# A change to a kernel

A Trainium2 kernel in Tile for eight cores. Each change is traced through the code before it is run; then its result is given, and at the end why.

## The inputs

From the reference program:

~~~python
kernel_name = 'mk_seq_postln_d1_jaxref_r8_59decb'
_drawn_inputs = setup_float32
def setup_float32(seed: int=0):
    np.random.seed(seed)
    _w = jnp.asarray
    def _L0_attn_setup():
        import jax, jax.numpy as jnp
        import numpy as np
        B, T, D = (2, 256, 512)
        H, KVH = (32, 8)
        HD = D // H
        key = jax.random.key(0)
        ks = jax.random.split(key, 5)
        s = 0.02
        return {'x': jax.random.normal(ks[0], (B, T, D), dtype=jnp.float32), 'Wq': jax.random.normal(ks[1], (D, D), dtype=jnp.float32) * s, 'bq': jnp.zeros((D,), dtype=jnp.float32), 'Wk': jax.random.normal(ks[2], (D, KVH * HD), dtype=jnp.float32) * s, 'bk': jnp.zeros((KVH * HD,), dtype=jnp.float32), 'Wv': jax.random.normal(ks[3], (D, KVH * HD), dtype=jnp.float32) * s, 'bv': jnp.zeros((KVH * HD,), dtype=jnp.float32), 'Wo': jax.random.normal(ks[4], (D, D), dtype=jnp.float32) * s, 'bo': jnp.zeros((D,), dtype=jnp.float32)}
    _L0_attn_in = _L0_attn_setup()
    def _L0_ffn_setup():
        import jax, jax.numpy as jnp
        import numpy as np
        HIDDEN = 512
        INTER = 1376
        def _ternary_quantize(w):
            scale = jnp.mean(jnp.abs(w))
            return jnp.clip(jnp.round(w / scale), -1.0, 1.0) * scale
        key = jax.random.key(0)
        kx, kg, ku, kd = jax.random.split(key, 4)
        x = jax.random.normal(kx, (2, 256, HIDDEN), dtype=jnp.float32)
        w_gate = _ternary_quantize(jax.random.normal(kg, (INTER, HIDDEN), dtype=jnp.float32) * 0.02)
        w_up = _ternary_quantize(jax.random.normal(ku, (INTER, HIDDEN), dtype=jnp.float32) * 0.02)
        w_down = _ternary_quantize(jax.random.normal(kd, (HIDDEN, INTER), dtype=jnp.float32) * 0.02)
        return {'x': x, 'w_gate': w_gate, 'w_up': w_up, 'w_down': w_down}
    _L0_ffn_in = _L0_ffn_setup()
    _d = {'L0_attn_x': _L0_attn_in['x'], 'L0_attn_Wq': _L0_attn_in['Wq'], 'L0_attn_bq': _L0_attn_in['bq'], 'L0_attn_Wk': _L0_attn_in['Wk'], 'L0_attn_bk': _L0_attn_in['bk'], 'L0_attn_Wv': _L0_attn_in['Wv'], 'L0_attn_bv': _L0_attn_in['bv'], 'L0_attn_Wo': _L0_attn_in['Wo'], 'L0_attn_bo': _L0_attn_in['bo'], 'L0_ffn_w_gate': _L0_ffn_in['w_gate'], 'L0_ffn_w_up': _L0_ffn_in['w_up'], 'L0_ffn_w_down': _L0_ffn_in['w_down']}
    _x0 = _d['L0_attn_x']
    _d['L0_attn_x'] = jax.random.normal(jax.random.fold_in(jax.random.key(0), 1), (4, 256, 512), dtype=_x0.dtype)
    del _x0
    return _d
def setup_float32(seed=0):
    import zlib
    import numpy as np
    out = dict(_drawn_inputs(seed))
    spreads = {'L0_attn_bq': (0.0, 0.8),
     'L0_attn_bk': (0.0, 0.8),
     'L0_attn_bv': (0.0, 0.1),
     'L0_attn_bo': (0.0, 0.1)}
    factors = {'L0_attn_Wq': 8.0, 'L0_attn_Wk': 8.0}
    for name, (base, spread) in spreads.items():
        noise = np.random.default_rng([zlib.crc32(name.encode()), seed]).standard_normal(out[name].shape)
        drawn = base * np.exp(spread * noise) if base else spread * noise
        out[name] = jnp.asarray(drawn.astype(out[name].dtype))
    for name, factor in factors.items():
        out[name] = (out[name] * factor).astype(out[name].dtype)
    return out
def setup_inputs():
    return {k: jnp.asarray(v).astype(jnp.bfloat16) for k, v in setup_float32(0).items()}
~~~

## The kernel

This version passes the check below.

~~~python
from concourse import mybir
import concourse.bass as bass
from concourse.replica_groups import PhysicalAddress, get_dma_mask_from_physical, logical_to_physical_core_id
A = mybir.ActivationFunctionType
ALU = mybir.AluOpType
AX = mybir.AxisListType
BF = mybir.dt.bfloat16
F32 = mybir.dt.float32
I8 = mybir.dt.int8
I16 = mybir.dt.int16
NEG = -1.0e30
EPS = 1e-5
C = 0.5 - 2.0 ** -16
ALL = ("core_a", "core_b", "hbm")
def input_shard_spec():
    return {
        "L0_attn_x": (("core_a", "core_b"), None, None),
        "L0_ffn_w_gate": (ALL, None),
        "L0_ffn_w_up": (ALL, None),
        "L0_ffn_w_down": (ALL, None),
    }
def route(arm, rank):
    chip = arm.logical - arm.logical % 8
    phys = logical_to_physical_core_id(chip + rank, arm.node_id_4)
    return PhysicalAddress.from_phys(phys), get_dma_mask_from_physical(arm.pa.phys, phys)
class InOrder:
    def __init__(self, tc, eng):
        self.tc, self.eng = tc, eng
    def __getattr__(self, name):
        fn = getattr(self.eng, name)
        def call(*args, **kw):
            return self.tc.keep_in_program_order(fn(*args, **kw))
        return call
def kernel(tc, ins, outs):
    nc = tc.nc
    x = ins["L0_attn_x"]
    out = outs[0]
    sp, pe, act, dve, pool = (InOrder(tc, e) for e in (nc.sync, nc.tensor, nc.scalar, nc.vector, nc.gpsimd))
    with tc.sbuf_pool(name="sb", bufs=1) as sb, tc.psum_pool(name="ps", bufs=1) as ps:
        def psa(name, dt=F32, shape=(128, 512)):
            return ps.tile(list(shape), dt, name=name, tag="a", bufs=3)
        def psb(name, dt=F32, shape=(128, 512)):
            return ps.tile(list(shape), dt, name=name, tag="b", bufs=1)
        def psd(name, dt=F32, shape=(128, 2, 512)):
            return ps.tile(list(shape), dt, name=name, tag="d", bufs=1)
        def psc(name, dt=F32, shape=(128, 512)):
            return ps.tile(list(shape), dt, name=name, tag="c", bufs=2)
        zz = sb.tile([128, 128], BF, name="zz")
        dve.memset(zz[:], 0.0)
        brow = sb.tile([128, 1024], BF, name="brow")
        dve.tensor_copy(out=brow[:].rearrange("p (a c) -> p a c", c=128),
                        in_=zz[:].unsqueeze(1).broadcast_to([128, 8, 128]))
        wide = sb.tile([128, 384], BF, name="wide")
        dve.memset(wide[:], 0.0)
        ident = wide[:, 128:256]
        ones = sb.tile([128, 256], BF, name="ones")
        dve.memset(ones[:], 1.0)
        mske = sb.tile([128, 2], F32, name="mske")
        dve.memset(mske[:, 0:1], 0.0)
        dve.memset(mske[:, 1:2], 0.25)
        for T in range(4):
            dve.memset(mske[32 * T:32 * T + 16, 0:1], 0.25)
            dve.memset(mske[32 * T:32 * T + 16, 1:2], 0.0)
        epsc = sb.tile([128, 1], F32, name="epsc")
        dve.memset(epsc[:], EPS)
        pid_dv = nc.vector.partition_id()
        pid_pe = nc.tensor.partition_id()
        ppe = nc.tensor.snap(pid_pe % 2)
        xt = sb.tile([128, 2, 512], BF, name="xt")
        xv = x[0].rearrange("(t p) d -> t p d", p=128)
        sp.dma_start(out=xt[:, 0], in_=xv[0])
        act.dma_start(out=xt[:, 1], in_=xv[1])
        warm = sb.tile([128, 1], F32, name="warm")
        act.activation(out=warm[:], in_=zz[:, 0:1], func=A.Exp)
        wk = sb.tile([128, 4, 128], BF, name="wk")
        sp.dma_start(out=wk[:], in_=ins["L0_attn_Wk"].rearrange("(p k) c -> p k c", k=4))
        wq = sb.tile([128, 2, 2, 512], BF, name="wq")
        wqv = ins["L0_attn_Wq"].rearrange("(p h k) c -> h p k c", h=2, k=2)
        sp.dma_start(out=wq[:, 0], in_=wqv[0])
        sp.dma_start(out=wq[:, 1], in_=wqv[1])
        wv = sb.tile([128, 4, 128], BF, name="wv")
        sp.dma_start(out=wv[:], in_=ins["L0_attn_Wv"].rearrange("(p k) c -> p k c", k=4))
        def bias(name, lo, n, eng=sp):
            eng.dma_start(out=brow[0:1, lo:lo + n], in_=ins[name].rearrange("(o c) -> o c", o=1))
        bias("L0_attn_bk", 256, 128, act)
        act.dma_start(out=brow[0:2, 0:256].rearrange("e (g d) -> e g d", g=16),
                      in_=ins["L0_attn_bq"].rearrange("(g e d) -> e g d", g=16, e=2))
        wgn = sb.tile([128, 2, 512], BF, name="wgn")
        wun = sb.tile([128, 2, 512], BF, name="wun")
        for wn, key in ((wgn, "L0_ffn_w_gate"), (wun, "L0_ffn_w_up")):
            sp.dma_start(out=wn[0:86], in_=ins[key].rearrange("(s p) h -> p s h", s=2))
        bias("L0_attn_bv", 384, 128)
        bias("L0_attn_bo", 512, 512)
        wdn = sb.tile([128, 768], BF, name="wdn")
        sp.dma_start(out=wdn[0:64, :], in_=ins["L0_ffn_w_down"][:, 0:768])
        sp.dma_start(out=wdn[64:128, 0:736], in_=ins["L0_ffn_w_down"][:, 640:1376])
        wo = sb.tile([128, 4, 512], BF, name="wo")
        for j in range(4):
            sp.dma_start(out=wo[:, j, :], in_=ins["L0_attn_Wo"].rearrange("(g j d) c -> j g d c", g=8, j=4)[j])
        pool.affine_select(out=ident, in_=zz[:], compare_op=ALU.not_equal, fill=1.0,
                           base=0, pattern=[[-1, 128]], channel_multiplier=1)
        pair = sb.tile([128, 2, 128], BF, name="pair")
        pool.affine_select(out=pair[:], in_=zz[:].unsqueeze(1).broadcast_to([128, 2, 128]),
                           compare_op=ALU.not_equal, fill=1.0,
                           base=0, pattern=[[-1, 2], [0, 128]], channel_multiplier=1)
        ipat = sb.tile([128, 2, 4, 32], BF, name="ipat")
        pool.affine_select(out=ipat[:], in_=zz[:].rearrange("p (j r) -> p j r", j=4).unsqueeze(1)
                           .broadcast_to([128, 2, 4, 32]), compare_op=ALU.not_equal, fill=1.0,
                           base=-64, pattern=[[-32, 2], [0, 4], [-1, 32]], channel_multiplier=1)
        strips = sb.tile([64, 2, 128], BF, name="strips")
        pool.affine_select(out=strips[:], in_=zz[0:64].unsqueeze(1).broadcast_to([64, 2, 128]),
                           compare_op=ALU.is_ge, fill=NEG,
                           base=0, pattern=[[1, 2], [-1, 128]], channel_multiplier=2)
        sel = sb.tile([64, 2, 128], BF, name="sel")
        pool.affine_select(out=sel[:], in_=zz[0:64].unsqueeze(1).broadcast_to([64, 2, 128]),
                           compare_op=ALU.not_equal, fill=-1.0,
                           base=-32, pattern=[[-1, 2], [0, 128]], channel_multiplier=1)
        ST = sb.tile([128, 3, 3, 2, 128], BF, name="ST")
        MV = sb.tile([128, 4, 4, 128], BF, name="MV")
        MP = sb.tile([128, 2, 4, 128], BF, name="MP")
        dve.tensor_copy(out=MV[:].rearrange("p t (c b) q -> p (t c) (b q)", c=2),
                        in_=ipat[:].rearrange("p b j r -> p (b j r)").unsqueeze(1).broadcast_to([128, 8, 256]))
        pool.memset(ST[64:128, 0, 2], 0.0)
        pool.memset(MP[:, 0], 0.0)
        def strips_to(T):
            dve.tensor_copy(out=ST[64:128, T, 0:2].rearrange("p b c k -> p (b c) k"),
                            in_=strips[:, bass.ds(pid_dv % 2, 1), :].broadcast_to([64, 4, 128]))
        def sel_to(eng, T):
            eng.tensor_copy(out=ST[0:64, T].rearrange("p b c k -> p b (c k)"),
                            in_=sel[:].rearrange("p c k -> p (c k)").unsqueeze(1).broadcast_to([64, 3, 256]))
        strips_to(0)
        sel_to(dve, 0)
        vaug = sb.tile([128, 2, 8, 17], BF, name="vaug")
        dve.memset(vaug[:, :, :, 16:17], 1.0)
        gT = sb.tile([128, 4, 8, 172], BF, name="gT")
        uT = sb.tile([128, 4, 8, 172], BF, name="uT")
        dT = sb.tile([128, 8, 11, 64], BF, name="dT")
        every = sb.tile([128, 8, 512], BF, name="every")
        mg = sb.tile([128, 4, 172], BF, name="mg")
        mu = sb.tile([128, 4, 172], BF, name="mu")
        md = sb.tile([128, 11, 64], BF, name="md")
        dve.memset(md[96:128, 10, :], 0.0)
        def dummy(tile, n):
            for _ in range(n):
                pe.matmul(tile[:], lhsT=zz[:], rhs=zz[:].unsqueeze(1).broadcast_to([128, 4, 128]), start=True, stop=True)
        with tc.collective(replica_groups=[list(range(8))], sems=10,
                           shared_outs=[gT[:], uT[:], dT[:], every[:]]) as cc:
            wm = psb("wm")
            dummy(wm, 3)
            pxs = [psc("px", BF, (128, 4, 128)) for _ in range(2)]
            for t in range(2):
                for k in range(4):
                    pe.transpose(pxs[t][:, k, :], xt[:, t, :].rearrange("p (c k) -> p k c", k=4)[:, k, :], ident)
            dummy(wm, 1)
            xT = sb.tile([128, 4, 256], BF, name="xT")
            act.copy(out=xT[:, :, 0:128], in_=pxs[0][:])
            dve.tensor_copy(out=xT[:, :, 128:256], in_=pxs[1][:])
            pqs = [psa("pq", F32, (128, 2, 128)) for _ in range(2)]
            pk = psa("pk", F32, (128, 2, 128))
            for t in range(2):
                for k in range(4):
                    pe.matmul(pk[:, t], lhsT=wk[:, k, :], rhs=xT[:, k, 128 * t:128 * t + 128],
                              start=(t == 0 and k == 0), stop=False)
            pe.matmul(pk[:].rearrange("p t k -> p (t k)"), lhsT=brow[:, 256:384], rhs=ones[:], start=False, stop=True)
            wqr = sb.tile([128, 4, 4, 8, 16], BF, name="wqr")
            def reorder(eng, k):
                eng.tensor_copy(out=wqr[:, k], in_=wq[:, k // 2, k % 2, :].rearrange("p (g j d) -> p j g d", g=8, j=4))
            reorder(dve, 0)
            reorder(dve, 1)
            bqr = sb.tile([128, 2, 8, 16], BF, name="bqr")
            dve.tensor_copy(out=bqr[:], in_=brow[:, 0:256].rearrange("p (g i d) -> p i g d", g=8, i=2))
            reorder(dve, 2)
            reorder(dve, 3)
            for slot in (1, 2):
                pool.tensor_copy(out=ST[:, slot], in_=ST[:, 0])
            pool.memset(MP[:, 1], 0.0)
            keo = sb.tile([128, 3, 2, 128], BF, name="keo")
            ksb = sb.tile([128, 2, 128], BF, name="ksb")
            act.copy(out=ksb[:], in_=pk[:])
            for a in range(2):
                m = mske[0:32, a:a + 1]
                dve.tensor_scalar(out=ST[0:32, 0, 0, a], in0=ksb[0:32, 0], scalar1=m, scalar2=None, op0=ALU.mult)
                act.activation(out=ST[0:32, 0, 1, a], in_=ksb[0:32, 1], func=A.Copy, scale=m)
            dve.tensor_copy(out=ST[0:32, 0, 2], in_=ST[0:32, 0, 0])
            for a in range(2):
                m = mske[:, a:a + 1]
                pool.tensor_scalar(out=keo[:, 0:2, a], in0=ksb[:], scalar1=m, scalar2=0.0, op0=ALU.mult, op1=ALU.add)
            pool.tensor_copy(out=keo[:, 2], in_=keo[:, 0])
            def st_k(eng, T):
                eng.tensor_copy(out=ST[0:32, T % 3].rearrange("p t a k -> p (t a k)"),
                                in_=keo[32 * T:32 * T + 32].rearrange("p t a k -> p (t a k)"))
            def q_part(k):
                for j in range(4):
                    pe.matmul(pqs[j // 2][:, j % 2, :], lhsT=wqr[:, k, j].rearrange("p g d -> p (g d)"),
                              rhs=xT[:, k, bass.ds(ppe, 128, step=2)], start=False, stop=(k == 3 and j % 2 == 1))
            for i, pq in enumerate(pqs):
                pe.matmul(pq[:], lhsT=bqr[:, i].rearrange("p g d -> p (g d)"), rhs=pair[:], start=True, stop=False)
            q_part(0)
            q_part(1)
            q_part(2)
            q_part(3)
            qsb = sb.tile([128, 4, 4, 32], BF, name="qsb")
            qo = qsb[:].rearrange("p b j r -> p j b r")
            m0 = MV[0:32, 0].rearrange("p b (j r) -> p j b r", j=4)
            dve.tensor_copy(out=m0[:, 0:2], in_=pqs[0][0:32].rearrange("p j (b r) -> p j b r", b=4))
            act.copy(out=m0[:, 2:4], in_=pqs[1][0:32].rearrange("p j (b r) -> p j b r", b=4))
            dve.tensor_copy(out=qo[:, 0:2], in_=pqs[0][:].rearrange("p j (b r) -> p j b r", b=4))
            act.copy(out=qo[:, 2:4], in_=pqs[1][:].rearrange("p j (b r) -> p j b r", b=4))
            def mv_q(eng, T):
                eng.tensor_copy(out=MV[0:32, T], in_=qsb[32 * T:32 * T + 32].rearrange("p b j r -> p b (j r)"))
            st_k(pool, 1)
            mv_q(pool, 1)
            st_k(pool, 2)
            mv_q(pool, 2)
            def vals(t):
                pv = psc("pv", F32, (128, 128))
                for k in range(4):
                    pe.matmul(pv[:], lhsT=xT[:, k, 128 * t:128 * t + 128], rhs=wv[:, k, :], start=(k == 0), stop=False)
                pe.matmul(pv[:], lhsT=ones[:, 0:128], rhs=brow[:, 384:512], start=False, stop=True)
                return pv
            def vals_copy(t, pv):
                act.copy(out=vaug[:, t, :, 0:16], in_=pv[:].rearrange("p (g d) -> p g d", g=8))
            incs = []
            def ffn_shard(wn, tile):
                for k in range(4):
                    for s in range(2):
                        pe.transpose(tile[:, k, 86 * s:86 * s + 86], wn[0:86, s, 128 * k:128 * k + 128],
                                     ident[0:86, 0:86])
            def ffn_send(mine, dst, sem, tile):
                act.copy(out=mine[:], in_=tile[:])
                incs.append(cc.remote_dma_broadcast_einops(dst[:], mine[:], remote_sem=cc.sems[sem],
                                                           repeat="R p k f -> S p k R f"))
            def down_shard():
                pwd = psd("pwd", BF, (128, 6, 2, 64))
                for c in range(6):
                    n = 128 if c < 5 else 96
                    pe.transpose(pwd[0:n, c].rearrange("p a h -> p (a h)"), wdn[:, 128 * c:128 * c + n], ident)
                return pwd
            def down_send(pwd):
                dve.tensor_scalar(out=md[:, 0:10, :].rearrange("p (a c) h -> p c a h", a=2), in0=pwd[:, 0:5],
                                  scalar1=128.0, scalar2=None, op0=ALU.mult)
                dve.tensor_scalar(out=md[0:96, 10, :], in0=pwd[0:96, 5, 1], scalar1=128.0, scalar2=None, op0=ALU.mult)
                incs.append(cc.remote_dma_broadcast_einops(dT[:].rearrange("p r a h -> p r (a h)"),
                                                           md[:].rearrange("p a h -> p (a h)"),
                                                           remote_sem=cc.sems[2], repeat="R p f -> S p R f"))
            on = sb.tile([128, 4, 8, 16], BF, name="on")
            live = {}
            srcs = {}
            def scores(T, b):
                S, M = ST[:, T % 3], MV[:, T]
                w = 64 if b % 2 == 0 else 128
                if b == 0:
                    srcs[T] = [psa("s01")]
                s = srcs[T][0] if b < 2 else psa("s")
                if b < 2:
                    sv = s[:, 128 * b:128 * b + 2 * w].rearrange("p (a k) -> p a k", a=2)
                    pe.matmul(sv, lhsT=M[:, b, :], rhs=S[:, 0, :, 0:w], start=True, stop=True)
                else:
                    sv = s[:, 0:256 + 2 * w].rearrange("p (a k) -> p a k", a=2)
                    pe.matmul(sv[:, :, 0:128], lhsT=M[:, b, :], rhs=S[:, 2], start=True, stop=True)
                    pe.matmul(sv[:, :, 128:128 + w], lhsT=M[:, b, :], rhs=S[:, 1, :, 0:w], start=True, stop=True)
                srcs[T].append(sv)
            def reduce_max(T, b):
                dve.tensor_reduce(out=MP[:, T % 2, b, 32:34], in_=srcs[T][1 + b], axis=AX.X, op=ALU.max)
            def maxrows(T, half):
                if half == 0:
                    live[T, "pm"] = psc("pm", BF, (128, 4, 128))
                pm = live[T, "pm"][:, 2 * half:2 * half + 2]
                for b in range(2):
                    pe.transpose(pm[:, b, :], MP[:, T % 2, 2 * half + b, :], ident)
                (dve.tensor_copy if T == 3 and half else act.copy)(
                    out=MV[32:34, T, 2 * half:2 * half + 2], in_=pm[32:34])
            def scores_t(T, var, par_out):
                lo = 0 if var == 0 else 2
                for par in range(2):
                    pe.matmul(par_out[:, par], lhsT=ST[:, T % 3, var, par, :], rhs=MV[:, T, lo:lo + 2, :],
                              start=True, stop=True)
            def upper(T):
                st = psb("st", F32, (128, 2, 2, 128))
                scores_t(T, 0, st)
                pt = sb.tile([128, 2, 2, 128], BF, name="pt", bufs=3)
                act.activation(out=pt[:], in_=st[:], func=A.Exp)
                live[T, 0] = pt
            def lower(T):
                st = psd("st2", F32, (128, 2, 2, 2, 128))
                scores_t(T, 2, st[:, 0])
                scores_t(T, 1, st[:, 1])
                live[T, "st"] = st
            def lower_exp(T):
                pt = sb.tile([128, 2, 2, 2, 128], BF, name="pt2", bufs=3)
                act.activation(out=pt[:].rearrange("p v a b q -> p (v a b q)"),
                               in_=live[T, "st"][:].rearrange("p v a b q -> p (v a b q)"), func=A.Exp)
                live[T, 2], live[T, 1] = pt[:, 0], pt[:, 1]
            def last_lower(T):
                for var in (2, 1):
                    st = psa("st3", F32, (128, 2, 2, 128))
                    scores_t(T, var, st)
                    pt = sb.tile([128, 2, 2, 128], BF, name="pt", bufs=3)
                    act.activation(out=pt[:], in_=st[:], func=A.Exp)
                    live[T, var] = pt
            def values(T):
                p0, p2, p1 = (live[T, var] for var in (0, 2, 1))
                o = psc("o", F32, (128, 4, 2, 17))
                for b in range(4):
                    for par in range(2):
                        g = 2 * T + par
                        pe.matmul(o[:, b, par, :], lhsT=(p0, p2)[b // 2][:, par, b % 2, :], rhs=vaug[:, 0, g, :],
                                  start=True, stop=(b < 2))
                        if b >= 2:
                            pe.matmul(o[:, b, par, :], lhsT=p1[:, par, b - 2, :], rhs=vaug[:, 1, g, :],
                                      start=False, stop=True)
                live[T, "o"] = o
            def reciprocal(T):
                rec = sb.tile([128, 4, 2, 1], F32, name="rec", bufs=2)
                dve.reciprocal(out=rec[:], in_=live[T, "o"][:, :, :, 16:17])
                live[T, "rec"] = rec
            def normalize(T):
                dve.tensor_tensor(out=on[:, :, 2 * T:2 * T + 2, :], in0=live[T, "o"][:, :, :, 0:16],
                                  in1=live[T, "rec"][:].broadcast_to([128, 4, 2, 16]), op=ALU.mult)
            pwg = psb("pwg", BF, (128, 4, 172))
            pwu = psd("pwu", BF, (128, 4, 172))
            ffn_shard(wgn, pwg)
            ffn_shard(wun, pwu)
            ffn_send(mg, gT, 0, pwg)
            ffn_send(mu, uT, 1, pwu)
            for b in range(4):
                scores(0, b)
            for b in range(2):
                reduce_max(0, b)
            for b in range(2):
                reduce_max(0, 2 + b)
            pv0 = vals(0)
            maxrows(0, 0)
            vals_copy(0, pv0)
            upper(0)
            scores(1, 0)
            scores(1, 1)
            for b in range(2):
                reduce_max(1, b)
            pv1 = vals(1)
            maxrows(0, 1)
            vals_copy(1, pv1)
            scores(1, 2)
            scores(1, 3)
            for T in range(4):
                if T < 3:
                    for b in range(2):
                        reduce_max(T + 1, 2 + b)
                if T < 3:
                    maxrows(T + 1, 0)
                    lower(T)
                    lower_exp(T)
                else:
                    last_lower(T)
                if T:
                    values(T - 1)
                    if T == 3:
                        down_send(down_shard())
                    reciprocal(T - 1)
                if T < 2:
                    scores(T + 2, 0)
                    scores(T + 2, 1)
                    reduce_max(T + 2, 0)
                if T:
                    normalize(T - 1)
                if T < 2:
                    reduce_max(T + 2, 1)
                if T < 3:
                    maxrows(T + 1, 1)
                    upper(T + 1)
                if T < 2:
                    scores(T + 2, 2)
                    scores(T + 2, 3)
                if T == 0:
                    st_k(pool, 3)
                    mv_q(pool, 3)
            values(3)
            reciprocal(3)
            normalize(3)
            wm3 = psa("wm3")
            pys = [psa("py", F32, (128, 256)) for _ in range(2)]
            for h in range(2):
                cs = slice(256 * h, 256 * h + 256)
                pe.matmul(pys[h][:], lhsT=ones[:, 0:128], rhs=brow[:, 512 + 256 * h:768 + 256 * h], start=True, stop=False)
                for t in range(2):
                    pe.matmul(pys[h][:], lhsT=wide[:, bass.ds(ppe + 128 * (1 - t), 128, step=2)], rhs=xt[:, t, cs],
                              start=False, stop=False)
            act.activation(out=warm[:], in_=epsc[:], func=A.Sqrt)
            oT = sb.tile([128, 4, 4, 32], BF, name="oT")
            for hb in range(2):
                pot = psc("pot", BF, (128, 2, 4, 32))
                for b in (2 * hb, 2 * hb + 1):
                    pe.transpose(pot[:, b % 2].rearrange("p j r -> p (j r)"),
                                 on[:, b].rearrange("p g d -> p (g d)"), ident)
                (dve.tensor_copy if hb == 0 else act.copy)(out=oT[:, :, 2 * hb:2 * hb + 2, :],
                                                           in_=pot[:].rearrange("p b j r -> p j b r"))
            dummy(wm3, 1)
            for h in range(2):
                for j in range(4):
                    pe.matmul(pys[h][:], lhsT=oT[:, j].rearrange("p b r -> p (b r)"),
                              rhs=wo[:, j, 256 * h:256 * h + 256], start=False, stop=(j == 3))
            dummy(wm3, 7)
            def layernorm(srcs, dst, nm, order=None):
                stt = sb.tile([128, 2, 6], F32, name=nm + "s")
                for h in (order or (0, 1)):
                    dve.bn_stats(out=stt[:, h, :], in_=srcs[h])
                mv = sb.tile([128, 2], F32, name=nm + "m")
                dve.bn_aggr(out=mv[:], in_=stt[:])
                sd = sb.tile([128, 1], F32, name=nm + "d")
                act.activation(out=sd[:], in_=mv[:, 1:2], func=A.Sqrt, bias=epsc[:])
                cen = sb.tile([128, 256], F32, name=nm + "c")
                dve.tensor_scalar(out=cen[:], in0=srcs[1], scalar1=mv[:, 0:1], scalar2=None, op0=ALU.subtract)
                rs = sb.tile([128, 1], F32, name=nm + "r")
                dve.reciprocal(out=rs[:], in_=sd[:])
                act.activation(out=dst[:, 256:512], in_=cen[:], func=A.Copy, scale=rs[:])
                dve.tensor_scalar(out=dst[:, 0:256], in0=srcs[0], scalar1=mv[:, 0:1], scalar2=rs[:],
                                  op0=ALU.subtract, op1=ALU.mult)
            x1 = sb.tile([128, 512], BF, name="x1")
            layernorm([pys[0][:], pys[1][:]], x1, "l1")
            x1T = sb.tile([128, 4, 128], BF, name="x1T")
            for h in range(2):
                px1 = psc("px1", BF, (128, 2, 128))
                for k in range(2):
                    pe.transpose(px1[:, k, :], x1[:, 256 * h + 128 * k:256 * h + 128 * k + 128], ident)
                dve.tensor_copy(out=x1T[:, 2 * h:2 * h + 2], in_=px1[:])
            act.activation(out=warm[:], in_=zz[:, 0:1], func=A.Silu)
            for s, dst in ((0, gT), (1, uT), (2, dT)):
                cc.wait_inc(cc.sems[s], incs[s], acquire=[dst[:]])
            gv = gT[:].rearrange("p k r f -> p k (r f)")
            uv = uT[:].rearrange("p k r f -> p k (r f)")
            iq = sb.tile([128, 11, 128], BF, name="iq")
            pds = []
            groups = [(0, 4), (4, 4), (8, 2), (10, 1)]
            st8 = {}
            def gate_up(gi):
                g0, n = groups[gi]
                if gi == 2:
                    pg = psd("pg", F32, (128, 2, 4, 128))[:, 0, 0:n]
                else:
                    pg = (psb if gi == 0 else psa)("pg", F32, (128, n, 128))
                pu = (psb if gi == 2 else psa)("pu", F32, (128, n, 128))
                m = 128 if g0 < 10 else 96
                for pw, wv_ in ((pg, gv), (pu, uv)):
                    for q in range(n):
                        a = g0 + q
                        for k in range(4):
                            pe.matmul(pw[0:m, q, :], lhsT=wv_[:, k, 128 * a:128 * a + m], rhs=x1T[:, k, :],
                                      start=(k == 0), stop=(k == 3))
                st8[gi] = pg, pu
            def silu(gi):
                g0, n = groups[gi]
                m = 128 if g0 < 10 else 96
                pg, pu = st8[gi]
                sg = sb.tile([128, n, 128], F32, name="sg", tag="sg", bufs=3)
                act.activation(out=sg[0:m], in_=pg[0:m], func=A.Silu, scale=1.0 / 128.0)
                st8[gi] = sg, pu
            def inter(gi):
                g0, n = groups[gi]
                m = 128 if g0 < 10 else 96
                sg, pu = st8[gi]
                v = sb.tile([128, n, 128], F32, name="v", tag="v", bufs=3)
                dve.tensor_tensor(out=v[0:m], in0=sg[0:m], in1=pu[0:m], op=ALU.mult)
                st8[gi] = v
            def sign(gi):
                g0, n = groups[gi]
                m = 128 if g0 < 10 else 96
                v = st8[gi]
                s = sb.tile([128, n, 128], F32, name="s", tag="s", bufs=3)
                act.activation(out=s[0:m], in_=v[0:m], func=A.Sign)
                st8[gi] = v, s
            def quant(gi):
                g0, n = groups[gi]
                m = 128 if g0 < 10 else 96
                v, s = st8[gi]
                w = sb.tile([128, n, 128], I16, name="w", tag="w", bufs=2)
                dve.scalar_tensor_tensor(out=w[0:m], in0=s[0:m], scalar=-C, in1=v[0:m], op0=ALU.mult, op1=ALU.add)
                return w
            def clip(gi, w):
                g0, n = groups[gi]
                m = 128 if g0 < 10 else 96
                dve.tensor_scalar(out=iq[0:m, g0:g0 + n], in0=w[0:m], scalar1=127.0, scalar2=-128.0,
                                  op0=ALU.min, op1=ALU.max)
            def down(gi, halves):
                g0, n = groups[gi]
                for h in halves:
                    for a in range(g0, g0 + n):
                        m = 128 if a < 10 else 96
                        pe.matmul(pds[h][:], lhsT=iq[0:m, a, :], rhs=dT[0:m, 4 * h:4 * h + 4, a, :],
                                  start=(a == 0), stop=(a == 10))
            for gi in range(4):
                gate_up(gi)
            pds.extend(psc("pd", F32, (128, 256)) for _ in range(2))
            silu(0)
            inter(0)
            sign(0)
            silu(1)
            w0 = quant(0)
            inter(1)
            clip(0, w0)
            silu(2)
            inter(2)
            sign(1)
            clip(1, quant(1))
            sign(2)
            silu(3)
            inter(3)
            clip(2, quant(2))
            sign(3)
            clip(3, quant(3))
            down(0, (0, 1))
            down(1, (0, 1))
            for h in range(2):
                down(2, (h,))
                down(3, (h,))
            signs, y2s, cs = [], [], []
            for h in range(2):
                s = sb.tile([128, 256], F32, name=f"ds{h}")
                act.activation(out=s[:], in_=pds[h][:], func=A.Sign)
                signs.append(s)
            for h in range(2):
                w = sb.tile([128, 256], I8, name=f"dw{h}")
                dve.scalar_tensor_tensor(out=w[:], in0=signs[h][:], scalar=-C, in1=pds[h][:], op0=ALU.mult, op1=ALU.add)
                y2 = sb.tile([128, 256], F32, name=f"y2{h}")
                (pool, dve)[h].tensor_tensor(out=y2[:], in0=w[:], in1=x1[:, 256 * h:256 * h + 256], op=ALU.add)
                y2s.append(y2[:])
            act.activation(out=warm[:], in_=epsc[:], func=A.Sqrt)
            mine = sb.tile([128, 512], BF, name="mine")
            layernorm(y2s, mine, "l2")
            for arm in tc.SwitchCoreId([mybir.EngineType.Pool, mybir.EngineType.SP, mybir.EngineType.Activation], n=256):
                rank = arm.logical % 8
                if rank:
                    pa, mask = route(arm, 0)
                    cc.remote_dma(every[:, rank, :], mine[:], remote_sem=cc.sems[2 + rank],
                                  pid=pa.pnc, routing_id=pa.rid, dma_engine_mask=mask)
                else:
                    rows = out.rearrange("b (i s) d -> b s i d", s=2)
                    nc.sync.dma_start(out=rows[0, 0], in_=mine[:])
                    for q, r in enumerate((1, 2, 4, 5, 6, 3, 7)):
                        pr, _ = route(arm, r)
                        inc = get_dma_mask_from_physical(pr.phys, arm.pa.phys).bit_count()
                        cc.wait_inc(cc.sems[2 + r], inc, acquire=[every[:, r, :]])
                        (nc.sync, nc.scalar)[q % 2].dma_start(out=rows[r // 2, r % 2], in_=every[:, r, :])
~~~

## The check

Each version is built for the chip and then run in the instruction-level simulator with its race detector on. The run must end, and the outputs must be finite and agree with the reference within bounds. A version can fail by a data race, a semaphore race, a deadlock, NaN or inf, wrong values, a read of memory that it has not written, or a refusal by the build. The simulator fills memory that was never written with NaN and refuses most reads of bytes that still belong to an earlier tile. Tile gives a tile its slot at its first write; tiles of one tag take their slots in the order in which the code first writes them, while other ready work may be reordered; a deadlock over slots is found when the kernel is built.

## Change 1, to the kernel above

~~~diff
--- before.py
+++ after.py
@@ -97,6 +97,10 @@
         wo = sb.tile([128, 4, 512], BF, name="wo")
         for j in range(4):
             sp.dma_start(out=wo[:, j, :], in_=ins["L0_attn_Wo"].rearrange("(g j d) c -> j g d c", g=8, j=4)[j])
+        wo3 = sb.tile([128, 512], BF, name="wo3")
+        for e in range(2):
+            sp.dma_start(out=wo3[:].rearrange("(j e d) c -> e j d c", j=4, e=2)[e],
+                         in_=ins["L0_attn_Wo"].rearrange("(g j d) c -> g j d c", g=8, j=4)[6 + e])
         pool.affine_select(out=ident, in_=zz[:], compare_op=ALU.not_equal, fill=1.0,
                            base=0, pattern=[[-1, 128]], channel_multiplier=1)
         pair = sb.tile([128, 2, 128], BF, name="pair")
@@ -231,19 +235,21 @@
                 incs.append(cc.remote_dma_broadcast_einops(dst[:], mine[:], remote_sem=cc.sems[sem],
                                                            repeat="R p k f -> S p k R f"))
             def down_shard():
-                pwd = psd("pwd", BF, (128, 6, 2, 64))
+                pwd = psa("pwd", BF, (128, 6, 2, 64))
                 for c in range(6):
                     n = 128 if c < 5 else 96
                     pe.transpose(pwd[0:n, c].rearrange("p a h -> p (a h)"), wdn[:, 128 * c:128 * c + n], ident)
                 return pwd
             def down_send(pwd):
-                dve.tensor_scalar(out=md[:, 0:10, :].rearrange("p (a c) h -> p c a h", a=2), in0=pwd[:, 0:5],
-                                  scalar1=128.0, scalar2=None, op0=ALU.mult)
-                dve.tensor_scalar(out=md[0:96, 10, :], in0=pwd[0:96, 5, 1], scalar1=128.0, scalar2=None, op0=ALU.mult)
+                act.activation(out=md[:, 0:10, :].rearrange("p (a c) h -> p c a h", a=2), in_=pwd[:, 0:5],
+                               func=A.Copy, scale=128.0)
+                act.activation(out=md[0:96, 10, :], in_=pwd[0:96, 5, 1], func=A.Copy, scale=128.0)
                 incs.append(cc.remote_dma_broadcast_einops(dT[:].rearrange("p r a h -> p r (a h)"),
                                                            md[:].rearrange("p a h -> p (a h)"),
                                                            remote_sem=cc.sems[2], repeat="R p f -> S p R f"))
             on = sb.tile([128, 4, 8, 16], BF, name="on")
+            on3 = sb.tile([128, 4, 2, 16], BF, name="on3")
+            pool.memset(on[:, :, 6:8, :], 0.0)
             live = {}
             srcs = {}
             def scores(T, b):
@@ -291,13 +297,12 @@
                 act.activation(out=pt[:].rearrange("p v a b q -> p (v a b q)"),
                                in_=live[T, "st"][:].rearrange("p v a b q -> p (v a b q)"), func=A.Exp)
                 live[T, 2], live[T, 1] = pt[:, 0], pt[:, 1]
-            def last_lower(T):
-                for var in (2, 1):
-                    st = psa("st3", F32, (128, 2, 2, 128))
-                    scores_t(T, var, st)
-                    pt = sb.tile([128, 2, 2, 128], BF, name="pt", bufs=3)
-                    act.activation(out=pt[:], in_=st[:], func=A.Exp)
-                    live[T, var] = pt
+            def last_lower(var):
+                st = psa("st3", F32, (128, 2, 2, 128))
+                scores_t(3, var, st)
+                pt = sb.tile([128, 2, 2, 128], BF, name="pt", bufs=3)
+                act.activation(out=pt[:], in_=st[:], func=A.Exp)
+                live[3, var] = pt
             def values(T):
                 p0, p2, p1 = (live[T, var] for var in (0, 2, 1))
                 o = psc("o", F32, (128, 4, 2, 17))
@@ -315,7 +320,7 @@
                 dve.reciprocal(out=rec[:], in_=live[T, "o"][:, :, :, 16:17])
                 live[T, "rec"] = rec
             def normalize(T):
-                dve.tensor_tensor(out=on[:, :, 2 * T:2 * T + 2, :], in0=live[T, "o"][:, :, :, 0:16],
+                dve.tensor_tensor(out=on[:, :, 2 * T:2 * T + 2, :] if T < 3 else on3[:], in0=live[T, "o"][:, :, :, 0:16],
                                   in1=live[T, "rec"][:].broadcast_to([128, 4, 2, 16]), op=ALU.mult)
             pwg = psb("pwg", BF, (128, 4, 172))
             pwu = psd("pwu", BF, (128, 4, 172))
@@ -350,18 +355,20 @@
                     maxrows(T + 1, 0)
                     lower(T)
                     lower_exp(T)
+                    if T:
+                        values(T - 1)
+                        reciprocal(T - 1)
                 else:
-                    last_lower(T)
-                if T:
-                    values(T - 1)
-                    if T == 3:
-                        down_send(down_shard())
-                    reciprocal(T - 1)
+                    last_lower(2)
+                    values(2)
+                    last_lower(1)
+                    reciprocal(2)
+                    normalize(2)
                 if T < 2:
                     scores(T + 2, 0)
                     scores(T + 2, 1)
                     reduce_max(T + 2, 0)
-                if T:
+                if 0 < T < 3:
                     normalize(T - 1)
                 if T < 2:
                     reduce_max(T + 2, 1)
@@ -374,36 +381,52 @@
                 if T == 0:
                     st_k(pool, 3)
                     mv_q(pool, 3)
+                if T == 2:
+                    pwd = down_shard()
+            down_send(pwd)
+            act.activation(out=warm[:], in_=epsc[:], func=A.Sqrt)
+            py = psd("py", F32, (128, 2, 512))
+            pys = [py[:, h, 0:256] for h in range(2)]
+            def residual(h):
+                pe.matmul(pys[h], lhsT=ones[:, 0:128], rhs=brow[:, 512 + 256 * h:768 + 256 * h], start=True, stop=False)
+                for t in range(2):
+                    pe.matmul(pys[h], lhsT=wide[:, bass.ds(ppe + 128 * (1 - t), 128, step=2)],
+                              rhs=xt[:, t, 256 * h:256 * h + 256], start=False, stop=False)
+            oT = sb.tile([128, 4, 4, 32], BF, name="oT")
+            oT3 = sb.tile([128, 4, 32], BF, name="oT3")
+            def project(h):
+                for j in range(4):
+                    pe.matmul(pys[h], lhsT=oT[:, j].rearrange("p b r -> p (b r)"),
+                              rhs=wo[:, j, 256 * h:256 * h + 256], start=False, stop=False)
+            residual(0)
+            pot = psc("pot", BF, (128, 4, 4, 32))
+            for b in range(4):
+                pe.transpose(pot[:, b].rearrange("p j r -> p (j r)"), on[:, b].rearrange("p g d -> p (g d)"), ident)
+            dve.tensor_copy(out=oT[:], in_=pot[:].rearrange("p b j r -> p j b r"))
             values(3)
             reciprocal(3)
             normalize(3)
+            residual(1)
+            project(0)
+            pot3 = psc("pot3", F32, (128, 4, 32))
+            for b in range(4):
+                for j in range(4):
+                    pe.matmul(pot3[32 * j:32 * j + 32, b, :], lhsT=on3[:, b].rearrange("p e d -> p (e d)"),
+                              rhs=ident[:, 32 * j:32 * j + 32], start=True, stop=True)
+            dve.tensor_copy(out=oT3[:], in_=pot3[:])
+            project(1)
             wm3 = psa("wm3")
-            pys = [psa("py", F32, (128, 256)) for _ in range(2)]
+            st1 = sb.tile([128, 2, 6], F32, name="l1s")
             for h in range(2):
-                cs = slice(256 * h, 256 * h + 256)
-                pe.matmul(pys[h][:], lhsT=ones[:, 0:128], rhs=brow[:, 512 + 256 * h:768 + 256 * h], start=True, stop=False)
-                for t in range(2):
-                    pe.matmul(pys[h][:], lhsT=wide[:, bass.ds(ppe + 128 * (1 - t), 128, step=2)], rhs=xt[:, t, cs],
-                              start=False, stop=False)
-            act.activation(out=warm[:], in_=epsc[:], func=A.Sqrt)
-            oT = sb.tile([128, 4, 4, 32], BF, name="oT")
-            for hb in range(2):
-                pot = psc("pot", BF, (128, 2, 4, 32))
-                for b in (2 * hb, 2 * hb + 1):
-                    pe.transpose(pot[:, b % 2].rearrange("p j r -> p (j r)"),
-                                 on[:, b].rearrange("p g d -> p (g d)"), ident)
-                (dve.tensor_copy if hb == 0 else act.copy)(out=oT[:, :, 2 * hb:2 * hb + 2, :],
-                                                           in_=pot[:].rearrange("p b j r -> p j b r"))
-            dummy(wm3, 1)
-            for h in range(2):
-                for j in range(4):
-                    pe.matmul(pys[h][:], lhsT=oT[:, j].rearrange("p b r -> p (b r)"),
-                              rhs=wo[:, j, 256 * h:256 * h + 256], start=False, stop=(j == 3))
+                pe.matmul(pys[h], lhsT=oT3[:].rearrange("p b r -> p (b r)"), rhs=wo3[:, 256 * h:256 * h + 256],
+                          start=False, stop=True)
+                dve.bn_stats(out=st1[:, h, :], in_=pys[h])
             dummy(wm3, 7)
-            def layernorm(srcs, dst, nm, order=None):
-                stt = sb.tile([128, 2, 6], F32, name=nm + "s")
-                for h in (order or (0, 1)):
-                    dve.bn_stats(out=stt[:, h, :], in_=srcs[h])
+            def layernorm(srcs, dst, nm, stt=None):
+                if stt is None:
+                    stt = sb.tile([128, 2, 6], F32, name=nm + "s")
+                    for h in range(2):
+                        dve.bn_stats(out=stt[:, h, :], in_=srcs[h])
                 mv = sb.tile([128, 2], F32, name=nm + "m")
                 dve.bn_aggr(out=mv[:], in_=stt[:])
                 sd = sb.tile([128, 1], F32, name=nm + "d")
@@ -416,7 +439,7 @@
                 dve.tensor_scalar(out=dst[:, 0:256], in0=srcs[0], scalar1=mv[:, 0:1], scalar2=rs[:],
                                   op0=ALU.subtract, op1=ALU.mult)
             x1 = sb.tile([128, 512], BF, name="x1")
-            layernorm([pys[0][:], pys[1][:]], x1, "l1")
+            layernorm(pys, x1, "l1", st1)
             x1T = sb.tile([128, 4, 128], BF, name="x1T")
             for h in range(2):
                 px1 = psc("px1", BF, (128, 2, 128))
~~~

### Trace

1. Hunks in order.
   - `wo3` `[128, 512]` BF, filled by two `sp.dma_start` through `"(j e d) c -> e j d c"`.
   - `pwd` moves from tag `d` to tag `a`, and `down_send` moves from `dve` to `act`.
   - `on3` `[128, 4, 2, 16]` is new, and `pool.memset` covers `on[:, :, 6:8, :]`.
   - `last_lower(var)` makes one tag `a` tile and one `pt` per call.
   - `normalize(3)` writes `on3`.
   - The loop now has the order `last_lower(2)`, `values(2)`, `last_lower(1)`, `reciprocal(2)`, `normalize(2)`. `down_shard` is issued at T=2, `down_send` after the loop.
   - `py` is one tag `d` tile of two banks. `pot` and `pot3` are tag `c`; `oT3` is new.
   - `layernorm` takes `stt`, with `st1` filled beforehand.

2. PSUM space. Tag `a` has 3 slots of one bank, `b` 1, `c` 2, and `d` one slot of 2*512*4 = 4096 bytes, two banks. The sum is 8. `pwd` is 6*2*64*2 = 1536 bytes, `pot` 1024 and `pot3` 512, each within a bank. SBUF grows by 1024 + 256 + 256 bytes and small statistics, so no sum is needed.

3. Tag `a`: can `pwd` wedge the rotation? The tiles before it are `s01` of T=3, `s(3,2)` and `s(3,3)`. `reduce_max(3, 0)` and `(3, 1)` run in trip T=1; `(3, 2)` and `(3, 3)` at the head of T=2. So `pwd` takes the `s01` slot, and the two `st3` tiles take the others. `wm3` then needs a free slot; `pwd`'s is released by the two `act.activation` calls. ACT reaches them after the `Exp` of both `st3` tiles, and those need only PE work already issued. No cycle.

4. `pt`, bufs=3, in first-write order: upper 0, 1, 2, 3, then var 2, then var 1. Var 2 reuses upper(1)'s slot, freed by `values(1)` in trip T=2. Var 1 reuses upper(2)'s slot, freed by `values(2)`, now issued before `last_lower(1)`. `values(2)` needs `live[2, 0]`, `live[2, 2]` and `live[2, 1]`, all made in earlier trips. `values(3)` finds all three of its keys.

5. Tag `c` near the end: `pm(3)`, `o(1)`, `o(2)`, `pot`, `o(3)`, `pot3`. `o(2)` follows `o(1)`, drained by `normalize(1)`. `pot` follows `pm(3)`, drained by `maxrows(3, 1)`. `o(3)` follows `o(2)`, drained by `normalize(2)`. `pot3` follows `pot`, drained by the `oT` copy. DVE order is `normalize(2)`, `oT` copy, `reciprocal(3)`, `normalize(3)`, `oT3` copy; PE order is `pot`, `values(3)`, `residual(1)`, `project(0)`, `pot3`. Each wait points to earlier work.

6. Tag `d`: `st2` of T=2 is read by `lower_exp(2)`, then `py` is written, then `pg` of group 2. `pg` waits for the first layernorm's reads, which precede `x1T`, on which PE already depends. `py[:, 0, 0:256]` and `py[:, 1, 0:256]` lie in different banks. Does a second `start=True` damage an open sum? `residual(1)` opens bank 1 while bank 0 is open. The Trainium skill's PSUM page limits the clear to the bank holding the output, so bank 0 keeps its bits. `bn_stats` of half 0 reads bank 0 while PE writes bank 1, so the halves do not collide.

7. Bytes of `on`. Heads 0 to 5 come from `normalize(0..2)`, heads 6 and 7 from the `pool.memset`. Hence `oT` partitions 96 to 127 are zero, and `project` adds nothing for those heads. The head 6 and 7 share must come from `oT3` and `wo3`.

8. `pot3`: `lhsT` is `on3[:, b]` as `[128, 32]`, `rhs` is `ident[:, 32 * j:32 * j + 32]`. Row m, column r of the result is `on3[32j + r, b, m]`, placed at partition 32j + m with m = 16e + d. For j=3 the output starts at partition 96, column tile 96. All four starts, 0/32/64/96, are quadrant starts, and each matmul is a complete group. `oT3` therefore has partitions (j e d) and columns (b r), which matches the row order intended for `wo3`.

9. `down_send` on ACT: `[128, 5, 2, 64]` in PSUM bf16 to an SBUF view of the same shape, scale 128. Only `pwd[0:96, 5, 1]` of the last chunk is read, which the 96-row transpose writes. `md[96:128, 10, :]` comes from the old memset. `incs` still gets gate, up, down in that order, so `incs[2]` matches `cc.sems[2]`.

10. `wo3`: who writes its 128 partitions? The view is `wo3[:].rearrange("(j e d) c -> e j d c", j=4, e=2)[e]`, shape `[4, 16, 512]`. Dim 0 is j, stepping 32 partitions; dim 1 is d, stepping 1 partition, count 16; dim 2 is c. Could j and d merge into one partition dimension? Merging would need 16 * 1 = 32, which is false, since e lies between them. So a non-leading dimension steps whole partitions.

11. Compare the other SBUF destinations. `wo[:, j, :]` has one partition dimension, and the `(g j d)` split is on the DRAM side. `brow[0:2, 0:256].rearrange("e (g d) -> e g d", g=16)` splits only the free dimension. `wn[0:86]` and `wdn[64:128, 0:736]` are plain partition ranges. Nothing among these loads has the form of `wo3`.

12. The Trainium skill's DMA page says such an SBUF access pattern builds and runs, but the partition comes from dim 0 only and later steps are applied inside that partition's row. Its exemption is a destination walked through a DGE shape register, and these lines name none. For e=0, j=0: d=0 lands on partition 0 at columns 0 to 511; d=1 lands on partition 0, 512 elements (1024 bytes) further, past the end of the 1024-byte tile row; d=15 lands 15360 bytes past its start. For j=3, e=1 the base is partition 112, with the same run past the end.

13. Under that addressing only partitions 0, 16, 32, 48, 64, 80, 96 and 112 of `wo3` receive data. The other 120 stay unwritten, and 15 of every 16 rows land in whatever follows `wo3`. The first reader is `rhs=wo3[:, 256 * h:256 * h + 256]`, which reads all 128 partitions. No other line writes `wo3`. Under a flat reading of the pattern, each Wo row would reach its intended partition and the layout would match step 8.

14. Weighing. The slot rotations, accumulation groups and `pot3` close. The finding is the destination pattern of `wo3`: an access running past the tile's row, with 120 partitions of the tile left unwritten before the last projection matmul. It does not depend on the schedule. The remaining doubt is whether the check addresses the pattern flat, in which case all else holds. The forecast is a failure by out-of-bounds access and read of unwritten memory.

Verdict before the run: it reads memory that it has not written, or goes out of bounds (chance of passing: 37 in 100).

### Result

The version read memory that it had not written, or went out of bounds.

~~~text
concourse.bass_interp.WorkerFailure: Worker process crashed during simulation: 1 (exit code 1), 2 (exit code 1), 3 (exit code 1), 4 (exit code 1), 5 (exit code 1), 6 (exit code 1), 7 (exit code 1), 8 (exit code 1)
Worker 1 raised ValueError: wo3_153: access pattern [[16384, 4], [1, 8192]] at element offset 0, with 2-byte elements, spans bytes [0, 16384) of each partition, counted from the tensor's first byte there, but the tensor's bytes there are [0, 1024). On trn2 a run past the end does not wrap into the next partition: it lands on whatever is allocated after the tensor in the same one. Keep the access inside the tensor, or allocate one tensor that covers the whole range
(The other workers' errors are in this exception's `raised`, and on stderr.)
~~~

## Trying a fix

Steps 10, 12 and 13 found this fault. The message's [[16384, 4], [1, 8192]] is j stepping 32 rows of 512, with d and c merged into 16 * 512. Offset 0 is e=0. Each of the eight (j, e) blocks needs its own plain range of 16 partitions.

~~~diff
--- before.py
+++ after.py
@@ -100,6 +100,7 @@
         wo3 = sb.tile([128, 512], BF, name="wo3")
         for e in range(2):
-            sp.dma_start(out=wo3[:].rearrange("(j e d) c -> e j d c", j=4, e=2)[e],
-                         in_=ins["L0_attn_Wo"].rearrange("(g j d) c -> g j d c", g=8, j=4)[6 + e])
+            for j in range(4):
+                lo, src = 32 * j + 16 * e, 64 * (6 + e) + 16 * j
+                sp.dma_start(out=wo3[lo:lo + 16, :], in_=ins["L0_attn_Wo"][src:src + 16, :])
         pool.affine_select(out=ident, in_=zz[:], compare_op=ALU.not_equal, fill=1.0,
                            base=0, pattern=[[-1, 128]], channel_multiplier=1)
~~~

The starts 32 * j + 16 * e cover partitions 0 to 127 once, and every destination ends inside its 1024-byte row. Source row 64 * (6 + e) + 16 * j + d matches the (j e d) order of oT3. Space is unchanged and six loads are added. The abort hid everything later, so the main risk is a second fault, chiefly pot3's output at partition 96; the trace found it sound. Chance of passing: 83 in 100.

The patched version was refused by the build.

~~~text
(TensorTensor: I-769)Source Kernel "test_kernel:timed_kernel"File "kernel.py",line 32 [INTERNAL_ERROR] [NCC_IBIR766] Instruction I-769 (TensorTensor) cannot run on engine Pool: the Pool engine does not support a mixed int/float TensorTensor (in0=int8, in1=bfloat16). This is an instruction-specific engine requirement. Please check if the opcode is allowed to run on this engine with this exact instruction configuration. - Please open a support ticket at https:/issues/new. You may also be able to obtain more information using the 'XLA_IR_DEBUG' and 'XLA_HLO_DEBUG' environment variables.
~~~

### A second try, on top of the first

The first fault is gone: the `wo3` access message no longer appears, and another fault that it hid now shows. The build refuses TensorTensor I-769 on Pool, with in0=int8 and in1=bfloat16. The line "kernel.py" 32 is likely the shared call in `InOrder`. The only `pool` issue of `tensor_tensor` is `(pool, dve)[h].tensor_tensor`: for h=0 it picks `pool`, `w` is the `I8` tile `dw0`, and `x1` is `BF`. Neither the change nor the first patch touches that line; uncovering it is all that the first patch did. The repair can add the same operands on an engine without this restriction. `dve` already runs the same mixed add for h=1. A float `w` would remove the rounding and saturation to int8, so the engine is changed instead of the dtype.

~~~diff
--- before.py
+++ after.py
@@ -546,5 +546,5 @@
                 dve.scalar_tensor_tensor(out=w[:], in0=signs[h][:], scalar=-C, in1=pds[h][:], op0=ALU.mult, op1=ALU.add)
                 y2 = sb.tile([128, 256], F32, name=f"y2{h}")
-                (pool, dve)[h].tensor_tensor(out=y2[:], in0=w[:], in1=x1[:, 256 * h:256 * h + 256], op=ALU.add)
+                dve.tensor_tensor(out=y2[:], in0=w[:], in1=x1[:, 256 * h:256 * h + 256], op=ALU.add)
                 y2s.append(y2[:])
             act.activation(out=warm[:], in_=epsc[:], func=A.Sqrt)
~~~

Both halves now use the form that `dve` already ran for h=1, and no mixed `tensor_tensor` is left on Pool. On `dve` the h=0 add follows the write of `dw0` and precedes both `bn_stats` of the second layernorm, so no cycle arises. No tile or slot changes. The remaining risk is another refusal behind this one, such as the mixed-position `pot3` matmuls, or values out of bounds. Chance of passing: 86 in 100.

The patched version passed the check.

The run confirms both patches together; the patched version was not run on a chip. The eight loads cure the first fault and keep the change whole. The second patch gives up adding half 0 on Pool while `dve` handles half 1. Two phrases of the second try, "another fault that it hid" and "uncovering it is all that the first patch did", say too much. The first patch also put the `wo3` rows in their places. The starting kernel has the same Pool line and is given as passing, so the runs do not explain why only this build refused it.

## Why change 1 failed

The first message and the Trainium skill's DMA page state the deciding rule: an SBUF-side pattern takes its partition from dim 0, and a run past the row stays in that partition. Before the change every Wo load split its rows on the DRAM side.

By the build's message, Pool takes no TensorTensor that mixes int and float inputs; the starting kernel, with the same Pool line, is given as passing.

On a chip the first fault would do harm: the page reports, measured on trn2, that such data lands in unrelated SBUF bytes, and 120 partitions of `wo3` would lack their weights (not run).

The trace in hindsight. The forecast was right. Steps 12 and 13 decided it, and their addressing and counts hold. One detail of step 2 is false, without effect: `st1` takes the place of the `l1s` tile of the same shape that `layernorm` made before, so SBUF does not grow by statistics. The result settles the doubt in step 14: the checker does not address the pattern flat. It stops at the access itself, so the read of unwritten memory that step 14 mentions was not reached. The trace never looked at the unchanged mixed add on Pool, which the build refused next. The patched version keeps the `py`, `pot3`, `on3` and tag `a` changes that steps 3 to 8 closed.

To carry over. When a change adds a DMA to or from an SBUF tile through a rearranged partition axis, check that only dim 0 of the SBUF-side pattern steps partitions. If a later dimension does, its step is applied inside one partition and runs past the tile's row, unless the DMA is a destination walked through a DGE shape register. Split such a DMA into plain partition ranges, or do the blocking on the DRAM side.
